# A change to a kernel

A Trainium2 kernel in raw Bass. Each change is traced through the code before it is run; then its result is given, and at the end why.

## The inputs

The reference program's inputs, by name, type and shape:

~~~text
L0_attn_x: float32 [8, 512, 256]
L0_attn_Wq: float32 [256, 256]
L0_attn_bq: float32 [256]
L0_attn_Wk: float32 [256, 256]
L0_attn_bk: float32 [256]
L0_attn_Wv: float32 [256, 256]
L0_attn_bv: float32 [256]
L0_attn_Wo: float32 [256, 256]
L0_attn_bo: float32 [256]
L0_ffn_w_gate: float32 [704, 256]
L0_ffn_w_up: float32 [704, 256]
L0_ffn_w_down: float32 [256, 704]
L1_attn_W_qkvz: float32 [256, 4096]
L1_attn_W_ba: float32 [256, 16]
L1_attn_conv_w: float32 [3072, 1, 4]
L1_attn_dt_bias: float32 [8]
L1_attn_A_log: float32 [8]
L1_attn_norm_weight: float32 [128]
L1_attn_W_out: float32 [1024, 256]
L1_ffn_fast_b: float32 [16, 16]
L1_ffn_w_fc: float32 [1024, 256]
L1_ffn_w_proj: float32 [256, 1024]
L1_ffn_u: float32 [1024, 16]
L1_ffn_v: float32 [16, 256]
L1_ffn_gate: float32 []
~~~

## The kernel

This version passes the check below. Parts that the changes do not touch are left out, as marked.

~~~python
from contextlib import ExitStack
import concourse.bass as bass
from concourse import mybir
from concourse.bass import ds
F32 = mybir.dt.float32
F32R = mybir.dt.float32r
I32 = mybir.dt.int32
BF16 = mybir.dt.bfloat16
ACT = mybir.ActivationFunctionType
ALU = mybir.AluOpType
AX = mybir.AxisListType
P = 128
B, N, D = 8, 512, 256
TPS = N // P
NT = B * TPS
DC = D // P
EPS_LN = 1e-5
BIG = 1e30
def row_to_all(v):
    return v.partition_broadcast(P)
def flat(ap):
    return ap.rearrange("p a b -> p (a b)")
class Stage:
    def __init__(self, nc, ctx, sems, name):
        self.nc, self.ctx, self.sems, self.name = nc, ctx, sems, name
    def sb(self, name, shape, dt=F32):
        return self.ctx.enter_context(self.nc.sbuf_tensor(f"{self.name}_{name}", shape, dt))
    def bank(self, name):
        return self.ctx.enter_context(self.nc.psum_tensor(f"{self.name}_{name}", [P, 512], F32))
    def sem(self, name):
        handle = self.nc.alloc_semaphore(name=f"{self.name}_{name}")
        self.sems.append(handle)
        return handle
# ... lines 34 to 37 left out
def attention(nc, sems, x, X, C, Wq, bq, Wk, bk, Wv, bv, Wo, bo):
    H = 16
    DK = D // H
    HS = 32
    GH = P // HS
# ... lines 43 to 49 stand in the diff
    AUG = DK
    RQ = 6
    RP = 4
    LAG = 2
    PAIRS = UNITS // 2
    HALF = P // 2
    with ExitStack() as ctx:
        st = Stage(nc, ctx, sems, "at")
        sb, bank, sem = st.sb, st.bank, st.sem
        ident = C["ident"]
        wq, wk = sb("wq", [P, DC, D]), sb("wk", [P, DC, D])
        wv, wo = sb("wv", [P, DC, D]), sb("wo", [P, DC, D])
        bqc, bkc, bqs = sb("bqc", [P, DC]), sb("bkc", [P, DC]), sb("bqs", [P, DC])
# ... lines 63 to 69 stand in the diff
        QS, KS = [sb(f"QS{i}", [P, W]) for i in range(2)], [sb(f"KS{i}", [P, W]) for i in range(2)]
        Vp = [sb(f"Vp{i}", [P, TPS, H, HS]) for i in range(2)]
        nm = [sb(f"nm{i}", [P, TPS, P]) for i in range(2)]
        PT = [sb(f"PT{i}", [P, GH, W]) for i in range(RP)]
# ... lines 74 to 76 left out
        OT = [sb(f"OT{i}", [P, DC, W]) for i in range(2)]
# ... lines 78 to 81 left out
        x_in = [sem(f"x_in{b}") for b in range(B)]
        w_in, b_in, o_in = sem("w_in"), sem("b_in"), sem("o_in")
        zero_done, const_step, id_done, iota_done = sem("zero_done"), sem("const_step"), sem("id_done"), sem("iota_done")
        m16_step, bias_step, ln_step, decay_done, qk_init = sem("m16_step"), sem("bias_step"), sem("ln_step"), sem("decay_done"), sem("qk_init")
        q_in, k_in = [sem(f"q_in{i}") for i in range(RQ)], [sem(f"k_in{i}") for i in range(RQ)]
        sum_out, rs_in, rs_out, rc_in = ([sem(f"{n}{i}") for i in range(2)] for n in ("sum_out", "rs_in", "rs_out", "rc_in"))
# ... lines 88 to 97 stand in the diff
        def at(s):
            return divmod(s, TPS)
        def has(u):
            return 0 <= u < UNITS
        def seq(b):
            return 0 <= b < B
        def ge(eng, s, n):
            if n > 0:
                eng.wait_ge(s, n)
        first, last = -4 * TPS, (UNITS + 3) * TPS
# ... lines 108 to 111 left out
        def set_of(s, i):
            return ring[(4 * (s - first) + i) % 3]
        with nc.Block() as block:
            @block.sync
            def _(sp):
# ... lines 117 to 127 left out
                sp.wait_ge(qk_init, 2 * RQ)
                for s in range(first, last):
                    u, k = at(s)
                    v = u + 3
                    if k == 1 and has(v) and v % 2 == 0:
# ... lines 133 to 139 stand in the diff
                            sp.wait_ge(ks_done, w + 1)
                            for j in range(GH):
                                o = i * HALF + j * DK
                                sp.dma_start(KT[lane(v + i)][j * HS:j * HS + DK, :], KS[w % 2][o:o + DK, :]).then_inc(k_in[lane(v + i)], 16)
# ... lines 144 to 166 left out
            def _(pool):
# ... lines 168 to 176 left out
                nc.gpsimd.affine_select(out=ident[:, :], in_=ident[:, :], compare_op=ALU.not_equal, fill=1.0,
                                        base=0, pattern=[[-1, P]], channel_multiplier=1).then_inc(id_done, 1)
# ... lines 179 to 181 left out
                nc.gpsimd.affine_select(out=maskb[:, :], in_=maskb[:, :], compare_op=ALU.is_ge, fill=-BIG,
                                        base=0, pattern=[[-1, P]], channel_multiplier=1).then_inc(id_done, 1)
                pool.wait_ge(id_done, 2)
                nc.gpsimd.tensor_copy(identb[:, :], ident[:, :]).then_inc(id_done, 1)
                nc.gpsimd.memset(mhalf[:, :], -0.5)
                for i in range(2):
                    nc.gpsimd.memset(nm[i][:, :, :], 0.0).then_inc(id_done, 1)
# ... lines 189 to 207 stand in the diff
                        ge(pool, y_done, 2 * (b - 1))
                        pool.wait_ge(x_in[b - 1], 16)
                        nc.gpsimd.tensor_tensor(xb[:, :, :], X[:, (b - 1) * TPS:b * TPS, :],
                                                bo_row[:, :].unsqueeze(1).broadcast_to([P, TPS, D]), ALU.add).then_inc(xb_done, 1)
                    if g == 2 and k == 1 and seq(b - 1):
                        pool.wait_ge(mv_done, b * TPS)
                        nc.gpsimd.tensor_scalar(rstd[:, :], mv[:, :, 1], EPS_LN, 1.0, ALU.add, ALU.mult).then_inc(eps_done, 1)
                        pool.wait_ge(eps_done, b)
                        nc.gpsimd.tensor_tensor(rstd[:, :], rstd[:, :], mhalf[:, :], ALU.pow).then_inc(rstd_done, 1)
# ... lines 217 to 225 stand in the diff
                for s in range(first, last):
                    u, k = at(s)
# ... lines 228 to 237 stand in the diff
                        if first_of_pair:
                            w, c = v // 2, v // 2 % DC
                            act.wait_ge(pq_mm, w + 1)
                            if w >= 2:
                                act.wait_ge(q_in[lane(v - 4)], 16 * GH * turn(v - 4))
# ... lines 243 to 250 left out
                    if k == 1 and has(u - 1):
# ... lines 252 to 256 left out
                        nc.scalar.copy(Ob[i1][:, :], psO[:, :]).then_inc(ob_done, 1)
                    if k == 3 and g == 0 and seq(b + 1):
                        act.wait_ge(xt_mm, 2 * (b + 1) + 1)
                        nc.scalar.copy(xT[:, 0, :], psM[:, :]).then_inc(xt_act, 1)
# ... lines 261 to 267 stand in the diff
                nc.vector.tensor_scalar(m16[:, :], m16i[:, :], float(AUG), None, ALU.is_equal).then_inc(m16_step, 1)
                dve.wait_ge(m16_step, 3)
# ... lines 270 to 288 stand in the diff
                        nc.vector.reciprocal(RS[w % 2][:, :], RS[w % 2][:, :]).then_inc(ri_done, 1)
                    if k == 2 and has(u - 2) and u % 2 == 1:
                        w = (u - 3) // 2
                        bw, cw = divmod(w, DC)
                        dve.wait_ge(rc_in[w % 2], 16 * 2 * GH * (w // 2 + 1))
# ... lines 294 to 351 left out
            def _(pe):
# ... lines 353 to 367 left out
                def project_out(bb, h):
                    for i in range(2):
                        t = 2 * h + i
                        for c in range(DC):
                            last_ = nc.tensor.matmul(psM[:, i * D:(i + 1) * D], OT[bb % 2][:, c, t * P:(t + 1) * P], wo[:, c, :],
                                                     start=c == 0, stop=c == DC - 1)
                    last_.then_inc(wo_mm, 1)
                for s in range(first, last):
                    u, k = at(s)
                    b, g = divmod(u, NG)
                    if has(u):
                        n = W - k * P
                        if k == 0:
# ... lines 381 to 394 stand in the diff
                        b3, c3 = divmod(v // 2, DC)
                        pe.wait_ge(xt_act, b3 + 1)
                        pe.wait_ge(xt_dve, b3 + 1)
                        ge(pe, v_done, 2 * min((u + 1) // NG + 1, B))
# ... lines 399 to 401 left out
                        for c in range(DC):
                            last_ = nc.tensor.matmul(psM[:, :], wq[:, c, c3 * P:(c3 + 1) * P], xT[:, c, :], start=c == 0, stop=c == DC - 1)
# ... lines 404 to 418 left out
                    if 0 <= s - LAG < SLOTS:
                        u1, k1 = at(s - LAG)
                        n = W - k1 * P
# ... lines 422 to 430 stand in the diff
                        last_.then_inc(pv_mm, 1)
                    v = u + 2
                    if has(v):
                        n = (k + 1) * P
                        if k == 0:
                            pe.wait_ge(q_in[lane(v)], 16 * GH * turn(v))
                            pe.wait_ge(k_in[lane(v)], 16 * GH * turn(v))
                        for p in range(2):
# ... lines 439 to 445 stand in the diff
                                                 start=True, stop=False)
                        for p in range(2):
                            for i in range(2):
                                last_ = nc.tensor.matmul(set_of(s, 2 + p)[:, i, k * P:n], identb[:, :], maskb[:, :], start=False, stop=True)
                            last_.then_inc(s_mm, 1)
                    if first_of_pair:
                        pe.wait_ge(qs_done, (u + 3) // 2 + 1)
                        for c in range(DC):
                            last_ = nc.tensor.matmul(psM[:, :], wk[:, c, c3 * P:(c3 + 1) * P], xT[:, c, :], start=c == 0, stop=c == DC - 1)
# ... lines 455 to 474 left out
    I = w_gate.shape[0]
# ... lines 476 to 487 left out
        sb, bank, sem = st.sb, st.bank, st.sem
        ident = C["ident"]
# ... lines 490 to 512 left out
        xg_ready, xq_ready, xt_mm, xt_out = sem("xg_ready"), sem("xq_ready"), sem("xt_mm"), sem("xt_out")
# ... lines 514 to 517 left out
        LAG = 2
# ... lines 519 to 759 left out
def delta_rule(nc, sems, X, C, W_qkvz, W_ba, conv_w, dt_bias, A_log, norm_weight, W_out):
    H, DK, CK = 8, P, 64
    CPT = P // CK
    NCH = N // CK
    CONVK = conv_w.shape[2]
    LEVELS = 6
    W = TPS * P
    HP = H // 2
    EPS = 1e-6
    G_, EG_, KF_, BETA_ = range(4)
    with ExitStack() as ctx:
        st = Stage(nc, ctx, sems, "gd")
        sb, bank, sem = st.sb, st.bank, st.sem
        ident = C["ident"]
# ... lines 774 to 778 left out
        nw_row = sb("nw_row", [P, DK])
        tab = sb("tab", [P, 4, NT, H])
# ... lines 781 to 791 stand in the diff
        gates = nc.dram_tensor("gates", (NT * H, P), F32, kind="Internal").ap()
        glast = nc.dram_tensor("glast", (NT * H, CPT), F32, kind="Internal").ap()
        bk = [[bank(f"bk{e}{i}") for i in range(4)] for e in E2]
        c_in, cst, mstep = sem("c_in"), sem("cst"), sem("mask_step")
        gxs, gxt_mm, gxt_out, ba_mm, ba_out = (sem(n) for n in ("gxs", "gxt_mm", "gxt_out", "ba_mm", "ba_out"))
        gchain, gact, gpe, gdve, gates_out, egl_in = (sem(n) for n in ("gate_dve", "gate_act", "gate_pe", "gate_rows",
                                                                       "gates_out", "egl_in"))
        with ExitStack() as tmp:
# ... lines 800 to 806 left out
            with nc.Block() as block:
# ... lines 808 to 823 left out
                @block.gpsimd
# ... lines 825 to 832 stand in the diff
                        act.wait_ge(gxt_mm, b * DC)
                        nc.scalar.copy(xs[:, :, :], X[:, ds(b * TPS, TPS), :]).then_inc(gxs, 1)
                        act.wait_ge(gxt_mm, b * DC + 1)
                        nc.scalar.copy(xT[:, 0, :], bk[0][0][:, :]).then_inc(gxt_out, 1)
# ... lines 837 to 852 left out
                def _(dve):
                    dve.wait_ge(cst, 4)
                    step = [0]
                    def mask(ins):
# ... lines 857 to 867 stand in the diff
                        for src, dst in ((ii, mU[l]), (jj, mL[l] if l < LEVELS - 1 else None)):
                            if dst is not None:
                                mask(nc.vector.tensor_scalar(m2[:, :], src[:, :], l, 1, ALU.logical_shift_right, ALU.bitwise_and))
                                mask(nc.vector.tensor_tensor(dst[:, :], m1[:, :], m2[:, :], ALU.mult))
# ... lines 872 to 940 left out
        K_, Q_, V_ = range(3)
        CV = (1, 0, 2)
        WCOL = (1, 0, 3, 2)
        PK, PQ_, PZ, PV = range(1, 5)
# ... lines 945 to 951 stand in the diff
        Y = [[sb(f"Y{e}{j}", [P, W]) for j in range(3)] for e in E2]
        TH = two("TH", [P, W])
        PQ = two("PQ", [P, TPS, CPT, 2, CK])
        kT, vT = two("kT", [P, W]), two("vT", [P, W])
        zth, zz = two("zth", [P, W]), two("zz", [P, TPS, DK])
# ... lines 957 to 964 stand in the diff
        y = sb("y", [P, TPS, D])
        stats, mv, rstd = sb("stats", [P, TPS, 6]), sb("mv", [P, TPS, 2]), sb("rstd", [P, TPS])
        def two_sems(*names):
            return [[sem(f"{n}{e}") for e in E2] for n in names]
# ... lines 969 to 979 left out
        xs_ready, xt_mm, xt_out, op_mm, y_done, st_done, mv_done, eps_done, rstd_done, ln_done = (
            sem(n) for n in ("xs_ready", "xt_mm", "xt_out", "op_mm", "y_done", "st_done", "mv_done", "eps_done", "rstd_done", "ln_done"))
        def cols(ap):
            return ap.unsqueeze(2).broadcast_to([P, TPS, P])
        def q_view(pq):
# ... lines 985 to 998 stand in the diff
                    body(b, b * HP + hp, hp * 2, (b, hp * 2 + 2), False)
# ... lines 1000 to 1007 left out
        with nc.Block() as block:
            @block.sync
            def _(sp):
                with sp.Fori(0, B) as b:
                    with sp.Fori(0, HP) as hp:
                        it = b * HP + hp
                        for e in E2:
                            h = hp * 2 + e
                            sp.wait_ge(proj_mm[e], it * 4)
# ... lines 1017 to 1024 stand in the diff
                    for e in E2:
                        pool.wait_ge(conv_done[e], it * 3)
# ... lines 1027 to 1039 stand in the diff
                        pool.nop(nofuse=True)
                        nc.gpsimd.tensor_copy(tk[e][:, :, :], tab[:, :, ds(b * TPS, TPS), ds(h0 + e, 1)].rearrange("p f t a -> p f (t a)"))
# ... lines 1042 to 1104 left out
            def _(act):
# ... lines 1106 to 1150 left out
                def pair(b, it, h0, nxt, last):
                    if last and nxt:
                        load_x(nxt[0])
                    for l in range(1, LEVELS):
                        if l == XT_LEVEL and last and nxt:
# ... lines 1156 to 1169 stand in the diff
                            nc.scalar.activation(KE[e][:, t, :], O[e][:, t, :], ACT.Square, accum_out=ms[:, e, t:t + 1]).then_inc(ms_done[e], 1)
                    for n in range(NCH):
                        t, c = n // CPT, n % CPT
                        q0 = (1 - c) * CK
# ... lines 1174 to 1197 left out
            def _(dve):
# ... lines 1199 to 1220 left out
                def front(it, done, heads, residual, after):
# ... lines 1222 to 1230 left out
                    for e in E2:
                        dve.wait_ge(ssk_done[e], it + 1)
                        dve.wait_ge(ms_done[e], it * TPS)
                        nc.vector.tensor_tensor(KK[e][:, :, :], tiles(bk[e][0]), cols(tk[e][:, KF_, :]), ALU.mult)
                        nc.vector.tensor_tensor(KE[e][:, :, :], tiles(bk[e][0]), cols(tk[e][:, EG_, :]), ALU.mult).then_inc(kk_done[e], 1)
                    dve.wait_ge(rk_done, it + 1)
                    for e in E2:
# ... lines 1238 to 1244 stand in the diff
                        dve.wait_ge(zth_done[e], it + 1)
                        nc.vector.scalar_tensor_tensor(flat(zz[e][:, :, :]), zth[e][:, :], 1.0, bk[e][2][:, :], ALU.add,
                                                       ALU.mult).then_inc(zz_done[e], 1)
                    for e in E2:
                        dve.wait_ge(nt_done[e], it + 1)
                        dve.wait_ge(ui_done[e], it + 1)
                        dve.nop(nofuse=True)
# ... lines 1252 to 1262 stand in the diff
                def pair(b, it, h0, nxt, last):
                    for l in range(1, LEVELS):
                        if l == XT_LEVEL and last and nxt:
                            x_out(nxt[0])
# ... lines 1267 to 1275 stand in the diff
                        if l == TV_LEVEL - 1:
                            for e in E2:
                                dve.wait_ge(tr_mm[e], it * 3 + 3)
                                nc.vector.tensor_tensor(VV[e][:, :, :], tiles(bk[e][2]), cols(rkinv[:, e, :]), ALU.mult).then_inc(vv_done[e], 1)
# ... lines 1280 to 1348 left out
            def _(pe):
# ... lines 1350 to 1355 left out
                def project(it, j, e, k):
                    if j == 0 and k == 0:
                        pe.wait_ge(w_in[e], it * 16 + 16)
                    ins = nc.tensor.matmul(bk[e][(0, 1, 2, 2)[j]][:, :], wh[e][:, k, WCOL[j] * DK:(WCOL[j] + 1) * DK], xT[:, k, :],
# ... lines 1360 to 1362 left out
                def transposes(it, j):
                    for e in E2:
                        pe.wait_ge(silu_done[e], it * 3 + j + 1)
                        for t in range(TPS):
                            src = q_tile(PQ[e], t) if j == Q_ else (kT if j == K_ else vT)[e][:, t * P:(t + 1) * P]
                            last = nc.tensor.transpose(bk[e][j][:, t * P:(t + 1) * P], src, ident[:, :])
                        last.then_inc(tr_mm[e], 1)
                def front(it, before):
                    transposes(it, K_)
# ... lines 1372 to 1380 stand in the diff
                        pe.wait_ge(ht_out[e], it)
                        for t in range(TPS):
                            for k in range(DC):
                                last = nc.tensor.matmul(bk[e][2][:, t * P:(t + 1) * P], xT[:, k, t * P:(t + 1) * P],
                                                        wh[e][:, k, 3 * DK:4 * DK], start=k == 0, stop=k == DC - 1)
                        last.then_inc(proj_mm[e], 1)
# ... lines 1387 to 1404 stand in the diff
                        for k in range(DC):
                            project(it, 3, e, k)
                def pair(b, it, h0, nxt, last):
                    for l in range(1, LEVELS):
                        if l == TV_LEVEL:
                            transposes(it, V_)
                        if l == XT_LEVEL and last and nxt:
                            for e in E2:
                                pe.wait_ge(vv_done[e], it + 1)
# ... lines 1414 to 1456 stand in the diff
                        r = slice(c * CK, (c + 1) * CK)
                        for e in E2:
                            if n == 0:
                                pe.wait_ge(kc_done[e], it + 1)
# ... lines 1461 to 1465 left out
                        for e in E2:
                            pe.wait_ge(w_done[e], it * NCH + n + 1)
                            pe.wait_ge(o1_done[e], it * NCH + n + 1)
                            nc.tensor.matmul(bk[e][3][:, DK:2 * DK], KK[e][r, t, :], V2[e][r, t, :], start=True, stop=True).then_inc(ds_mm[e], 1)
                        if c == CPT - 1:
# ... lines 1471 to 1481 stand in the diff
                        for e in E2:
                            pe.wait_ge(h_done[e], it + 1)
                            for t in range(TPS):
                                ins = nc.tensor.transpose(bk[e][2][:, t * P:(t + 1) * P], O[e][:, t, :], ident[:, :])
                            ins.then_inc(ht_mm[e], 1)
                        if last:
                            for e in E2:
                                pe.wait_ge(ht_out[e], it + 1)
                            for t in range(TPS):
                                for h in range(H):
                                    ins = nc.tensor.matmul(bk[t // 2][2][:, t % 2 * D:(t % 2 + 1) * D], hT[:, h, t * P:(t + 1) * P],
# ... lines 1493 to 1514 left out
    W = TPS * P
    with ExitStack() as ctx:
        st = Stage(nc, ctx, sems, "tf")
        sb, bank, sem = st.sb, st.bank, st.sem
        ident = C["ident"]
# ... lines 1520 to 1549 left out
        w_in, cst = sem("w_in"), sem("cst")
# ... lines 1551 to 1553 left out
        xg_ready, xt_mm, xt_out, xhi_done, xlo_done, t2_mm, t2_out, t2_hi, t2_done = (
            sem(n) for n in ("xg_ready", "xt_mm", "xt_out", "xhi_done", "xlo_done", "t2_mm", "t2_out", "t2_hi", "t2_done"))
# ... lines 1556 to 1754 left out
def build(nc, a, out, stages="ABCD"):
    sems = []
    with ExitStack() as ctx:
        X = ctx.enter_context(nc.sbuf_tensor("X", [P, NT, D], F32))
        C = {"ident": ctx.enter_context(nc.sbuf_tensor("ident", [P, P], F32))}
# ... lines 1760 to 1797 left out
~~~

## The check

Each version is built for the chip and then run in the instruction-level simulator with its race detector on. The run must end, and the outputs must be finite and agree with the reference within bounds. A version can fail by a data race, a semaphore race, a deadlock, NaN or inf, wrong values, a read of memory that it has not written, or a refusal by the build. The simulator fills memory that was never written with NaN and refuses most reads of bytes that still belong to an earlier tile. The race detector takes semaphore waits and drains, with what follows from them, as order. Queue order serves between TensorE's matmuls and transposes, except in the row-tile case below; on another engine it does not order a compute instruction's write after an earlier compute instruction's read, whatever the distance. It also counts as data races, when nothing orders them, two engines on one PSUM bank and 32-partition quadrant, reads included; two matmuls from different row tiles of one tiling mode into one bank and quadrant; and two Pool instructions in which different Q7 cores both read or both write the same 16 partitions, the cores being counted from each operand's start partition. A wait on an engine's compute instruction covers its earlier compute instructions. Most reads of SBUF or PSUM bytes last written under another tensor's name are refused, padding included.

## Change 1, to the kernel above

~~~diff
--- before.py
+++ after.py
@@ -43,7 +43,7 @@
     NG = H // GH
     SCALE = 1.0 / DK ** 0.5
     DECAY = 0.25
-    TOP = 3e38
+    LOW = -3e38
     W = TPS * P
     UNITS = B * NG
     SLOTS = UNITS * TPS
@@ -63,7 +63,7 @@
         bv_row, bo_row = sb("bv_row", [P, D]), sb("bo_row", [P, D])
         pid, m16i, m16, keep = sb("pid", [P, 1], I32), sb("m16i", [P, 1], I32), sb("m16", [P, 1]), sb("keep", [P, 1])
         identb, maskb = sb("identb", [P, P], BF16), sb("maskb", [P, P], BF16)
-        delta, dm = sb("delta", [P, W], I32), sb("dm", [P, W])
+        delta, ld, dm = sb("delta", [P, W], I32), sb("ld", [P, W]), sb("dm", [P, W])
         xT = sb("xT", [P, DC, W])
         QT = [sb(f"QT{i}", [P, W]) for i in range(RQ)]
         KT = [sb(f"KT{i}", [P, W]) for i in range(RQ)]
@@ -88,10 +88,10 @@
         oc_in = [[sem(f"oc_in{i}{j}") for j in range(2)] for i in range(2)]
         sums = nc.dram_tensor("sums", (2, 2 * GH, W), F32, kind="Internal").ap()
         inverse = nc.dram_tensor("inverse", (2, 2 * GH, W), F32, kind="Internal").ap()
-        (pq_mm, pk_mm, xt_mm, v_mm, wo_mm, nt_mm, s_mm, st_mm, pv_mm) = (
-            sem(n) for n in ("pq_mm", "pk_mm", "xt_mm", "v_mm", "wo_mm", "nt_mm", "s_mm", "st_mm", "pv_mm"))
-        (qs_done, ks_done, xt_act, xt_dve, v_done, max_done, q2_done, exp_done, pm_dve, pm_pool, ob_done, ri_done, ot_done) = (
-            sem(n) for n in ("qs_done", "ks_done", "xt_act", "xt_dve", "v_done", "max_done", "q2_done", "exp_done", "pm_dve",
+        (pq_mm, pk_mm, xt_mm, v_mm, wo_mm, nt_mm, s_mm, sta_mm, stb_mm, pv_mm) = (
+            sem(n) for n in ("pq_mm", "pk_mm", "xt_mm", "v_mm", "wo_mm", "nt_mm", "s_mm", "sta_mm", "stb_mm", "pv_mm"))
+        (qs_done, ks_done, xt_act, xt_dve, v_done, max_done, q2_done, add_done, expa_done, expb_done, sel_pool, pm_pool, ob_done, ri_done, ot_done) = (
+            sem(n) for n in ("qs_done", "ks_done", "xt_act", "xt_dve", "v_done", "max_done", "q2_done", "add_done", "expa_done", "expb_done", "sel_pool",
                              "pm_pool", "ob_done", "ri_done", "ot_done"))
         xb_done, y_done, st_done, mv_done, eps_done, rstd_done, ln_done = (
             sem(n) for n in ("xb_done", "y_done", "st_done", "mv_done", "eps_done", "rstd_done", "ln_done"))
@@ -133,7 +133,7 @@
                         w = v // 2
                         for i in range(2):
                             sp.wait_ge(qs_done, w + 1)
-                            ge(sp, st_mm, 2 * TPS * (v + i - RQ + 1))
+                            ge(sp, sta_mm, TPS * (v + i - RQ + 1))
                             for j in range(GH):
                                 o = i * HALF + j * DK
                                 sp.dma_start(QT[lane(v + i)][j * HS:j * HS + DK, :], QS[w % 2][o:o + DK, :]).then_inc(q_in[lane(v + i)], 16)
@@ -189,19 +189,23 @@
                 for i in range(2):
                     after(nc.gpsimd.memset(Vp[i][:, :, :, :], 0.0))
                     nc.gpsimd.memset(Vp[i][:, :, :, AUG:AUG + 1], 1.0).then_inc(id_done, 1)
-                pool.wait_ge(ln_step, 3)
+                pool.wait_ge(ln_step, 4)
                 nc.gpsimd.affine_select(out=dm[:, :], in_=dm[:, :], compare_op=ALU.is_ge, fill=0.0,
                                         base=0, pattern=[[1, W]], channel_multiplier=-1).then_inc(decay_done, 1)
-                pool.wait_ge(decay_done, 1)
+                nc.gpsimd.affine_select(out=ld[:, :], in_=ld[:, :], compare_op=ALU.is_ge, fill=LOW,
+                                        base=0, pattern=[[1, W]], channel_multiplier=-1).then_inc(decay_done, 1)
+                pool.wait_ge(decay_done, 2)
                 for s in range(first, last):
                     u, k = at(s)
                     b, g = divmod(u, NG)
-                    if has(u) and k < TPS - 1:
+                    if has(u):
                         n = W - k * P
-                        h0 = 2 if k == 0 else 0
-                        pool.wait_ge(exp_done, 2 * s + 2)
-                        nc.gpsimd.tensor_tensor(PT[s % RP][:, h0:GH, P:n], PT[s % RP][:, h0:GH, P:n],
-                                                dm[:, P:n].unsqueeze(1).broadcast_to([P, GH - h0, n - P]), ALU.mult).then_inc(pm_pool, 1)
+                        pool.wait_ge(expb_done, s + 1)
+                        nc.gpsimd.affine_select(out=PT[s % RP][:, 2:GH, 0:P], in_=PT[s % RP][:, 2:GH, 0:P], compare_op=ALU.is_ge, fill=0.0,
+                                                base=0, pattern=[[0, 2], [1, P]], channel_multiplier=-1).then_inc(sel_pool, 1)
+                        pool.wait_ge(sel_pool, s + 1)
+                        nc.gpsimd.tensor_tensor(PT[s % RP][:, 2:GH, 0:n], PT[s % RP][:, 2:GH, 0:n],
+                                                dm[:, 0:n].unsqueeze(1).broadcast_to([P, 2, n]), ALU.mult).then_inc(pm_pool, 1)
                     if g == 0 and k == 0 and seq(b - 1):
                         if b == 1:
                             pool.wait_ge(o_in, 4 * 16)
@@ -217,9 +221,11 @@
             @block.scalar
             def _(act):
                 act.wait_ge(ln_step, 1)
-                nc.scalar.activation(dm[:, :], dm[:, :], ACT.Ln).then_inc(ln_step, 1)
+                nc.scalar.activation(ld[:, :], ld[:, :], ACT.Ln).then_inc(ln_step, 1)
                 act.wait_ge(ln_step, 2)
-                nc.scalar.activation(dm[:, :], dm[:, :], ACT.Exp, scale=-DECAY).then_inc(ln_step, 1)
+                nc.scalar.mul(ld[:, :], ld[:, :], -DECAY).then_inc(ln_step, 1)
+                act.wait_ge(ln_step, 3)
+                nc.scalar.activation(dm[:, :], ld[:, :], ACT.Exp).then_inc(ln_step, 1)
                 act.wait_ge(b_in, 2 * 16)
                 nc.scalar.mul(bqs[:, :], bqc[:, :], SCALE).then_inc(bias_step, 1)
                 act.wait_ge(bias_step, 1)
@@ -228,10 +234,11 @@
                     b, g = divmod(u, NG)
                     if has(u):
                         n = W - k * P
-                        for p in range(2):
-                            act.wait_ge(st_mm, 2 * s + p + 1)
-                            ge(act, pv_mm, s - RP + 1)
-                            nc.scalar.activation(PT[s % RP][:, 2 * p:2 * p + 2, 0:n], set_of(s, p)[:, :, 0:n], ACT.Exp).then_inc(exp_done, 1)
+                        act.wait_ge(stb_mm, s + 1)
+                        ge(act, pv_mm, s - RP + 1)
+                        nc.scalar.activation(PT[s % RP][:, 2:GH, 0:n], set_of(s, 0)[:, :, 0:n], ACT.Exp).then_inc(expb_done, 1)
+                        act.wait_ge(add_done, s + 1)
+                        nc.scalar.activation(PT[s % RP][:, 0:2, 0:n], PT[s % RP][:, 0:2, 0:n], ACT.Exp).then_inc(expa_done, 1)
                     if k == 0:
                         v = u + 3
                         first_of_pair = has(v) and v % 2 == 0
@@ -261,7 +268,7 @@
             @block.vector
             def _(dve):
                 dve.wait_ge(iota_done, 2)
-                nc.vector.tensor_scalar(dm[:, :], delta[:, :], 1.0, None, ALU.max).then_inc(ln_step, 1)
+                nc.vector.tensor_scalar(ld[:, :], delta[:, :], 1.0, None, ALU.max).then_inc(ln_step, 1)
                 nc.vector.tensor_scalar(m16i[:, :], pid[:, :], HS - 1, None, ALU.bitwise_and).then_inc(m16_step, 1)
                 dve.wait_ge(m16_step, 1)
                 nc.vector.tensor_scalar(keep[:, :], m16i[:, :], float(AUG), None, ALU.is_lt).then_inc(m16_step, 1)
@@ -270,19 +277,17 @@
                 dve.wait_ge(zero_done, RQ)
                 for i in range(RQ):
                     nc.vector.tensor_scalar(KT[i][:, :], KT[i][:, :], m16[:, 0:1], None, ALU.subtract).then_inc(qk_init, 1)
-                dve.wait_ge(decay_done, 1)
+                dve.wait_ge(decay_done, 2)
                 dve.wait_ge(id_done, 7)
                 for s in range(first, last):
                     u, k = at(s)
                     b, g = divmod(u, NG)
                     if has(u):
                         n = W - k * P
-                        dve.wait_ge(exp_done, 2 * s + 2)
-                        nc.vector.scalar_tensor_tensor(PT[s % RP][:, :, 0:P], PT[s % RP][:, :, 0:P], TOP, dm[:, 0:P].unsqueeze(1).broadcast_to([P, GH, P]),
-                                                       ALU.min, ALU.mult).then_inc(pm_dve, 1)
-                        if k == 0:
-                            nc.vector.tensor_tensor(PT[s % RP][:, 0:2, P:n], PT[s % RP][:, 0:2, P:n],
-                                                    dm[:, P:n].unsqueeze(1).broadcast_to([P, 2, n - P]), ALU.mult).then_inc(pm_dve, 1)
+                        dve.wait_ge(sta_mm, s + 1)
+                        ge(dve, pv_mm, s - RP + 1)
+                        nc.vector.tensor_tensor(PT[s % RP][:, 0:2, 0:n], set_of(s, 1)[:, :, 0:n],
+                                                ld[:, 0:n].unsqueeze(1).broadcast_to([P, 2, n]), ALU.add).then_inc(add_done, 1)
                     if k == 3 and has(u - 1) and u % 2 == 0:
                         w = (u - 2) // 2
                         dve.wait_ge(rs_in[w % 2], 16 * (w // 2 + 1))
@@ -381,14 +386,15 @@
                             pe.wait_ge(q2_done, u + 1)
                         for p in range(2):
                             if p == 0:
-                                ge(pe, exp_done, 2 * s)
+                                ge(pe, add_done, s)
                             else:
                                 ge(pe, max_done, min(2 * (s + 7) + 1, 2 * SLOTS))
                             for i in range(2):
-                                r = slice((2 * p + i) * HS, (2 * p + i + 1) * HS)
+                                j = 2 * (1 - p) + i
+                                r = slice(j * HS, (j + 1) * HS)
                                 last_ = nc.tensor.matmul(set_of(s, p)[:, i, 0:n], KT[lane(u)][r, k * P:(k + 1) * P], QT[lane(u)][r, k * P:W],
                                                          start=True, stop=True)
-                            last_.then_inc(st_mm, 1)
+                            last_.then_inc(stb_mm if p == 0 else sta_mm, 1)
                     v = u + 3
                     first_of_pair = k == 0 and has(v) and v % 2 == 0
                     if first_of_pair:
@@ -422,9 +428,8 @@
                         if k1 == 0:
                             pe.wait_ge(v_done, 2 * (u1 // NG + 1))
                             ge(pe, ob_done, u1)
-                        pe.wait_ge(pm_dve, u1 * (TPS + 1) + k1 + 2)
-                        if k1 < TPS - 1:
-                            pe.wait_ge(pm_pool, u1 * (TPS - 1) + k1 + 1)
+                        pe.wait_ge(expa_done, s - LAG + 1)
+                        pe.wait_ge(pm_pool, s - LAG + 1)
                         for j in range(GH):
                             last_ = nc.tensor.matmul(psO[j * HS:(j + 1) * HS, k1 * P:W], Vp[u1 // NG % 2][:, k1, u1 % NG * GH + j, :],
                                                      PT[(s - LAG) % RP][:, j, 0:n], start=k1 == 0, stop=k1 == TPS - 1)
@@ -439,7 +444,7 @@
                             if p == 0:
                                 ge(pe, max_done, 2 * (s + 8))
                             else:
-                                ge(pe, exp_done, min(2 * s + 1, 2 * SLOTS))
+                                ge(pe, expb_done, min(s + 1, SLOTS))
                             for i in range(2):
                                 r = slice((2 * p + i) * HS, (2 * p + i + 1) * HS)
                                 nc.tensor.matmul(set_of(s, 2 + p)[:, i, 0:n], QT[lane(v)][r, k * P:(k + 1) * P], KT[lane(v)][r, 0:n],
@@ -781,11 +786,11 @@
         egl_row = sb("egl_row", [P, NT * H * CPT])
         HALF = NT * H // P
         ones = sb("ones", [P, CK])
-        maskc, identc = sb("maskc", [P, CK]), sb("identc", [P, CK])
-        jj, ii, jx = sb("jj", [P, CK], I32), sb("ii", [P, CK], I32), sb("jx", [P, CK], I32)
-        m1, m2 = sb("m1", [P, CK], I32), sb("m2", [P, CK], I32)
-        mU = [sb(f"mU{l}", [P, CK], I32) for l in range(LEVELS)]
-        mL = [sb(f"mL{l}", [P, CK], I32) for l in range(LEVELS - 1)]
+        maskc = sb("maskc", [P, P])
+        jj, ii, jx = sb("jj", [P, P], I32), sb("ii", [P, P], I32), sb("jx", [P, P], I32)
+        m1, m2 = sb("m1", [P, P], I32), sb("m2", [P, P], I32)
+        mU = [sb(f"mU{l}", [P, P], I32) for l in range(LEVELS)]
+        mL = [sb(f"mL{l}", [P, P], I32) for l in range(LEVELS - 1)]
         xs = sb("xs", [P, TPS, D])
         xT = sb("xT", [P, DC, W])
         mhalf = sb("mhalf", [P, 2 * TPS])
@@ -825,8 +830,14 @@
                 def _(pool):
                     nc.gpsimd.memset(ones[:, :], 1.0).then_inc(cst, 1)
                     nc.gpsimd.memset(mhalf[:, :], -0.5).then_inc(cst, 1)
-                    nc.gpsimd.iota(jj[:, :], pattern=[[0, CK]], base=0, channel_multiplier=1).then_inc(cst, 1)
-                    nc.gpsimd.iota(ii[:, :], pattern=[[1, CK]], base=0, channel_multiplier=0).then_inc(cst, 1)
+                    nc.gpsimd.iota(jj[:, :], pattern=[[0, P]], base=0, channel_multiplier=1).then_inc(cst, 1)
+                    nc.gpsimd.iota(ii[:, :], pattern=[[1, P]], base=0, channel_multiplier=0).then_inc(cst, 1)
+                    nc.gpsimd.memset(maskc[:, :], 0.0).then_inc(cst, 1)
+                    pool.wait_ge(cst, 5)
+                    nc.gpsimd.affine_select(out=maskc[:, :], in_=maskc[:, :], compare_op=ALU.is_ge, fill=-BIG,
+                                            base=0, pattern=[[1, P]], channel_multiplier=-1).then_inc(cst, 1)
+                    pool.wait_ge(cst, 6)
+                    nc.gpsimd.memset(maskc[0:CK, CK:P], -BIG).then_inc(cst, 1)
                 @block.scalar
                 def _(act):
                     with act.Fori(0, B) as b:
@@ -857,11 +868,7 @@
                         step[0] += 1
                         ins.then_inc(mstep, 1)
                         dve.wait_ge(mstep, step[0])
-                    mask(nc.vector.tensor_scalar(jj[:, :], jj[:, :], CK - 1, None, ALU.bitwise_and))
                     mask(nc.vector.tensor_tensor(jx[:, :], jj[:, :], ii[:, :], ALU.bitwise_xor))
-                    mask(nc.vector.tensor_scalar(identc[:, :], jx[:, :], 0, None, ALU.is_equal))
-                    mask(nc.vector.tensor_tensor(m1[:, :], ii[:, :], jj[:, :], ALU.is_lt))
-                    mask(nc.vector.tensor_scalar(maskc[:, :], m1[:, :], -BIG, None, ALU.mult))
                     for l in range(LEVELS):
                         mask(nc.vector.tensor_scalar(m1[:, :], jx[:, :], l, None, ALU.logical_shift_right))
                         mask(nc.vector.tensor_scalar(m1[:, :], m1[:, :], 1, None, ALU.is_equal))
@@ -945,7 +952,7 @@
         def two(name, shape, dt=F32):
             return [sb(f"{name}{e}", shape, dt) for e in E2]
         wh = two("wh", [P, DC, 4 * DK])
-        gb = two("gb", [P, TPS, CK])
+        gb = two("gb", [P, TPS, P])
         tk = two("tk", [P, 4, TPS])
         cwh = two("cwh", [P, 3, CONVK])
         eglh = two("eglh", [P, NCH])
@@ -957,8 +964,8 @@
         ssk, ssq, rk, rq, cc, cneg, rkinv, ra, fac, ms, t8 = (
             sb(n, [P, 2, TPS]) for n in ("ssk", "ssq", "rk", "rq", "cc", "cneg", "rkinv", "ra", "fac", "ms", "t8"))
         KK, KE, VV = two("KK", [P, TPS, DK]), two("KE", [P, TPS, DK]), two("VV", [P, TPS, DK])
-        NTm, AT = two("NT", [P, TPS, CK]), two("AT", [P, TPS, CK])
-        U, L, ZS = two("U", [P, TPS, CK]), two("L", [P, TPS, CK]), two("ZS", [P, TPS, CK])
+        NTm, AT = two("NT", [P, TPS, P]), two("AT", [P, TPS, P])
+        U, L, ZS = two("U", [P, TPS, P]), two("L", [P, TPS, P]), two("ZS", [P, TPS, P])
         V2, O = two("V2", [P, TPS, DK]), two("O", [P, TPS, DK])
         S = two("S", [P, DK])
         hT = sb("hT", [P, H, W])
@@ -985,14 +992,13 @@
             return flat(pq[:, :, :, :, :].rearrange("p t c s n -> p (t c) (s n)")).rearrange("p (t m) -> p t m", t=TPS)[:, :, CK:CK + P]
         def q_tile(pq, t):
             return flat(pq[:, t, :, :, :].rearrange("p c s n -> p (c s) n"))[:, CK:CK + P]
+        def kc_view(pq):
+            v = flat(pq[:, :, :, :, :].rearrange("p t c s n -> p (t c) (s n)")).rearrange("p (t s n) -> p t s n", t=TPS, n=CK)
+            return v[:, :, 0:2 * CPT:2 * CPT - 1, :]
         def tiles(b_):
             return b_[:, :].rearrange("p (t n) -> p t n", t=TPS)
-        def chunks(b_):
-            return b_[:, 0:TPS * CK].rearrange("p (t n) -> p t n", t=TPS)
-        def rows(c):
-            return slice(c * CK, (c + 1) * CK)
         def wide(m):
-            return m[:, :].unsqueeze(1).broadcast_to([P, TPS, CK])
+            return m[:, :].unsqueeze(1).broadcast_to([P, TPS, P])
         def pairs(eng, body):
             with eng.Fori(0, B - 1) as b:
                 with eng.Fori(0, HP - 1) as hp:
@@ -1017,8 +1023,7 @@
                             sp.dma_start(wh[e][:, :, :], Wq4[:, :, ds(h * 4 * DK, 4 * DK)]).then_inc(w_in[e], 16)
                             sp.wait_ge(at_done[e], it)
                             src = gates4[ds(b, 1), ds(h, 1), :, :].rearrange("a c t n -> (a c t) n")
-                            for c in range(CPT):
-                                sp.dma_start(gb[e][rows(c), :, :], src[:, rows(c)].partition_broadcast(CK)).then_inc(gb_in[e], 16)
+                            sp.dma_start(gb[e][:, :, :], src.partition_broadcast(P)).then_inc(gb_in[e], 16)
             @block.gpsimd
             def _(pool):
                 def prepare(b, it, h0):
@@ -1027,13 +1032,13 @@
                         pool.nop(nofuse=True)
                         nc.gpsimd.tensor_copy(cwh[e][:, :, :], cw[:, :, ds(h0 + e, 1), :].rearrange("p j a k -> p j (a k)")).then_inc(cwh_ready[e], 1)
                     for e in E2:
-                        pool.wait_ge(gb_in[e], it * CPT * 16 + CPT * 16)
+                        pool.wait_ge(gb_in[e], it * 16 + 16)
                         nc.gpsimd.tensor_tensor(gb[e][:, :, :], gb[e][:, :, :], wide(maskc), ALU.add).then_inc(gbm_done[e], 1)
                     for e in E2:
                         pool.wait_ge(vk_mm[e], it * 2)
                         pool.nop(nofuse=True)
-                        nc.gpsimd.tensor_copy(U[e][:, :, :], wide(identc))
-                        nc.gpsimd.tensor_copy(L[e][:, :, :], wide(identc)).then_inc(ui_done[e], 1)
+                        nc.gpsimd.tensor_copy(U[e][:, :, :], wide(ident))
+                        nc.gpsimd.tensor_copy(L[e][:, :, :], wide(ident)).then_inc(ui_done[e], 1)
                     for e in E2:
                         pool.wait_ge(s_done[e], it * NCH)
                         pool.wait_ge(o_done[e], it * TPS)
@@ -1156,14 +1161,13 @@
                             x_out(nxt[0])
                         for e in E2:
                             act.wait_ge(z_mm[e], it * LEVELS + l + 1)
-                            nc.scalar.copy(ZS[e][:, :, :], chunks(bk[e][3])).then_inc(zs_done[e], 1)
+                            nc.scalar.copy(ZS[e][:, :, :], tiles(bk[e][3])).then_inc(zs_done[e], 1)
                         if l == 1:
                             tanh(it, V_)
                     for e in E2:
                         act.wait_ge(vk_mm[e], it * 2 + 2)
-                        for c in range(CPT):
-                            done = nc.scalar.copy(PQ[e][:, :, c, c, :], chunks(bk[e][1 - c]))
-                        done.then_inc(kc_done[e], 1)
+                        nc.scalar.copy(kc_view(PQ[e]),
+                                       bk[e][1][:, :].rearrange("p (t c n) -> p t c n", t=TPS, c=CPT)).then_inc(kc_done[e], 1)
                     def squares(t):
                         for e in E2:
                             act.wait_ge(o_done[e], it * TPS + t + 1)
@@ -1238,7 +1242,7 @@
                         dve.wait_ge(e_done[e], it + 1)
                         dve.wait_ge(gq_mm[e], it * 2 + 1)
                         for t in range(TPS):
-                            last = nc.vector.scalar_tensor_tensor(NTm[e][:, t, :], bk[e][3][:, t * CK:(t + 1) * CK], cneg[:, e, t:t + 1],
+                            last = nc.vector.scalar_tensor_tensor(NTm[e][:, t, :], bk[e][3][:, t * P:(t + 1) * P], cneg[:, e, t:t + 1],
                                                                   gb[e][:, t, :], ALU.mult, ALU.mult)
                         last.then_inc(nt_done[e], 1)
                     for e in E2:
@@ -1252,11 +1256,11 @@
                         nc.vector.copy_predicated(U[e][:, :, :], wide(mU[0]), NTm[e][:, :, :])
                         dve.wait_ge(z_mm[e], it * LEVELS + 1)
                         dve.nop(nofuse=True)
-                        nc.vector.copy_predicated(L[e][:, :, :], wide(mL[0]), chunks(bk[e][3])).then_inc(u_done[e], 1)
+                        nc.vector.copy_predicated(L[e][:, :, :], wide(mL[0]), tiles(bk[e][3])).then_inc(u_done[e], 1)
                     after()
                     for e in E2:
                         dve.wait_ge(gq_mm[e], it * 2 + 2)
-                        nc.vector.tensor_tensor(AT[e][:, :, :], chunks(bk[e][1]), gb[e][:, :, :], ALU.mult).then_inc(at_done[e], 1)
+                        nc.vector.tensor_tensor(AT[e][:, :, :], tiles(bk[e][1]), gb[e][:, :, :], ALU.mult).then_inc(at_done[e], 1)
                     for s in range(1, CONVK):
                         for e in E2:
                             tap(it, V_, e, s)
@@ -1267,9 +1271,9 @@
                         for e in E2:
                             dve.wait_ge(y_mm[e], it * (LEVELS - 1) + l)
                             dve.nop(nofuse=True)
-                            ins = nc.vector.copy_predicated(U[e][:, :, :], wide(mU[l]), chunks(bk[e][0]))
+                            ins = nc.vector.copy_predicated(U[e][:, :, :], wide(mU[l]), tiles(bk[e][0]))
                             if l < LEVELS - 1:
-                                ins = nc.vector.copy_predicated(L[e][:, :, :], wide(mL[l]), chunks(bk[e][1]))
+                                ins = nc.vector.copy_predicated(L[e][:, :, :], wide(mL[l]), tiles(bk[e][1]))
                             ins.then_inc(u_done[e], 1)
                         if l == 1:
                             silu(it, V_)
@@ -1372,9 +1376,8 @@
                     for e in E2:
                         pe.wait_ge(s_done[e], it * NCH)
                         for t in range(TPS):
-                            for c in range(CPT):
-                                k_c = kT[e][:, t * P + c * CK:t * P + (c + 1) * CK]
-                                last = nc.tensor.matmul(bk[e][3][rows(c), t * CK:(t + 1) * CK], k_c, k_c, start=True, stop=True)
+                            k_t = kT[e][:, t * P:(t + 1) * P]
+                            last = nc.tensor.matmul(bk[e][3][:, t * P:(t + 1) * P], k_t, k_t, start=True, stop=True)
                         last.then_inc(gq_mm[e], 1)
                     before()
                     for e in E2:
@@ -1387,18 +1390,14 @@
                     transposes(it, Q_)
                     for e in E2:
                         pe.wait_ge(nt_done[e], it + 1)
-                        pe.nop(nofuse=True)
                         for t in range(TPS):
-                            for c in range(CPT):
-                                last = nc.tensor.matmul(bk[e][3][rows(c), t * CK:(t + 1) * CK], NTm[e][rows(c), t, :], identc[rows(c), :],
-                                                        start=True, stop=True)
+                            last = nc.tensor.transpose(bk[e][3][:, t * P:(t + 1) * P], NTm[e][:, t, :], ident[:, :])
                         last.then_inc(z_mm[e], 1)
                     for e in E2:
                         pe.wait_ge(ssq_done[e], it + 1)
                         for t in range(TPS):
-                            for c in range(CPT):
-                                last = nc.tensor.matmul(bk[e][1][rows(c), t * CK:(t + 1) * CK], kT[e][:, t * P + c * CK:t * P + (c + 1) * CK],
-                                                        q_tile(PQ[e], t)[:, rows(c)], start=True, stop=True)
+                            last = nc.tensor.matmul(bk[e][1][:, t * P:(t + 1) * P], kT[e][:, t * P:(t + 1) * P], q_tile(PQ[e], t),
+                                                    start=True, stop=True)
                         last.then_inc(gq_mm[e], 1)
                     for e in E2:
                         pe.wait_ge(zz_done[e], it + 1)
@@ -1414,43 +1413,30 @@
                             x_in(nxt[0])
                         for e in E2:
                             pe.wait_ge(u_done[e], it * LEVELS + l)
-                            pe.nop(nofuse=True)
                             for t in range(TPS):
-                                for c in range(CPT):
-                                    ins = nc.tensor.matmul(bk[e][3][rows(c), t * CK:(t + 1) * CK], NTm[e][rows(c), t, :], L[e][rows(c), t, :],
-                                                           start=True, stop=True)
+                                ins = nc.tensor.matmul(bk[e][3][:, t * P:(t + 1) * P], NTm[e][:, t, :], L[e][:, t, :], start=True, stop=True)
                             ins.then_inc(z_mm[e], 1)
                         for e in E2:
                             pe.wait_ge(zs_done[e], it * (LEVELS - 1) + l)
                             if l == 1:
                                 pe.wait_ge(kk_done[e], it + 1)
                                 pe.wait_ge(at_done[e], it + 1)
-                            pe.nop(nofuse=True)
                             for t in range(TPS):
-                                for c in range(CPT):
-                                    ins = nc.tensor.matmul(bk[e][0][rows(c), t * CK:(t + 1) * CK], ZS[e][rows(c), t, :], U[e][rows(c), t, :],
-                                                           start=True, stop=True)
+                                ins = nc.tensor.matmul(bk[e][0][:, t * P:(t + 1) * P], ZS[e][:, t, :], U[e][:, t, :], start=True, stop=True)
                             if l < LEVELS - 1:
                                 for t in range(TPS):
-                                    for c in range(CPT):
-                                        ins = nc.tensor.matmul(bk[e][1][rows(c), t * CK:(t + 1) * CK], U[e][rows(c), t, :], ZS[e][rows(c), t, :],
-                                                               start=True, stop=True)
+                                    ins = nc.tensor.matmul(bk[e][1][:, t * P:(t + 1) * P], U[e][:, t, :], ZS[e][:, t, :], start=True, stop=True)
                             ins.then_inc(y_mm[e], 1)
                     if last and nxt:
                         pe.wait_ge(xt_out, (nxt[0] + 1) * DC)
                     for e in E2:
                         pe.wait_ge(u_done[e], it * LEVELS + LEVELS)
                         pe.wait_ge(vv_done[e], it + 1)
-                        pe.nop(nofuse=True)
                         for t in range(TPS):
-                            for c in range(CPT):
-                                ins = nc.tensor.matmul(bk[e][2][rows(c), t * P:(t + 1) * P], U[e][rows(c), t, :], VV[e][rows(c), t, :],
-                                                       start=True, stop=True)
+                            ins = nc.tensor.matmul(bk[e][2][:, t * P:(t + 1) * P], U[e][:, t, :], VV[e][:, t, :], start=True, stop=True)
                         ins.then_inc(vk_mm[e], 1)
                         for t in range(TPS):
-                            for c in range(CPT):
-                                ins = nc.tensor.matmul(bk[e][1 - c][:, t * CK:(t + 1) * CK], KE[e][rows(c), t, :], U[e][rows(c), t, :],
-                                                       start=True, stop=True)
+                            ins = nc.tensor.matmul(bk[e][1][:, t * P:(t + 1) * P], KE[e][:, t, :], U[e][:, t, :], start=True, stop=True)
                         ins.then_inc(vk_mm[e], 1)
                     for n in range(NCH):
                         t, c = n // CPT, n % CPT
@@ -1471,11 +1457,7 @@
                             for e in E2:
                                 if t >= 1:
                                     pe.wait_ge(o_done[e], it * TPS + t)
-                                    pe.nop(nofuse=True)
-                                for c_ in range(CPT):
-                                    ins = nc.tensor.matmul(bk[e][2][rows(c_), 0:DK], AT[e][rows(c_), t, :], V2[e][rows(c_), t, :],
-                                                           start=True, stop=True)
-                                ins.then_inc(oi_mm[e], 1)
+                                nc.tensor.matmul(bk[e][2][:, 0:DK], AT[e][:, t, :], V2[e][:, t, :], start=True, stop=True).then_inc(oi_mm[e], 1)
                         if nxt:
                             project(it + 1, n // 4, n % 4 // 2, n % 2)
                     def heads_out():
~~~

### Trace

1. The diff, hunk by hunk.
 - Constants: `TOP` goes, `LOW = -3e38` comes. New SBUF `ld` [128,512], 2 KiB per partition.
 - Semaphores: `st_mm` splits into `sta_mm`/`stb_mm`; `exp_done`, `pm_dve` become `add_done`, `expa_done`, `expb_done`, `sel_pool`.
 - SP: QT reuse waits on `sta_mm`.
 - Pool: masks `dm` and `ld`; per slot selects and multiplies PT heads 2..3.
 - ACT: Ln, mul and Exp through `ld`; per slot exp of heads 2..3 from PSUM `set_of(s, 0)`, then in-place exp of heads 0..1.
 - DVE: per slot adds `ld` to `set_of(s, 1)` into PT heads 0..1.
 - PE: head order swapped, ring waits changed from `exp_done` to `add_done`/`expb_done`, PV waits changed.
 - Delta stage: masks, `gb`, NT, AT, U, L, ZS widen from 64 to 128 columns; `identc` goes; `maskc` is built on Pool; `gb_in` counts one DMA per head; `kc_view`; 64-row matmuls become 128-row ones; PE nops go.

2. Setup chain. DVE writes `ld` (`ln_step` 1), ACT Ln (2), mul (3), Exp into `dm` (4). Pool waits `ln_step` 4, so its in-place select of `ld` follows the last ACT read of it. `decay_done` reaches 2, and DVE waits for 2 before its first add. The semaphore tuple has 15 names against 15 strings. This closes.

3. Values. Heads 0..1: score plus `ld`, with -3e38 under the diagonal; a score of ordinary size leaves a finite sum whose exp is 0. Heads 2..3: can exp overflow above the causal limit and meet a 0 in `dm` as inf times 0? The select with `pattern=[[0, 2], [1, P]], channel_multiplier=-1` replaces every element with x < p by 0.0 first, and `pool.wait_ge(sel_pool, s + 1)` stands between. This closes. The operands are legal: DVE reads one PSUM and one SBUF tensor, and Pool touches only SBUF.

4. PT reuse. DVE and ACT both wait `pv_mm` s-3 before writing `PT[s % 4]`, so the PV of slot s-4 is over. PV of slot s-2 waits `expa_done` s-1 and `pm_pool` s-1. Both count one per slot, so they cover slot s-2. This closes.

5. Cycles. ACT slot s needs `stb_mm` s+1 from the start of PE slot s, then `add_done` s+1 from DVE slot s, which needs `sta_mm` s+1. PE's second prepass tile needs `expb_done` s+1, which ACT raises before it waits for the add. No cycle appears in the printed lines.

6. The PSUM ring in the steady state. `set_of(s, i)` is `ring[(4 * (s - first) + i) % 3]`, so number the tiles m = 4s+i; tiles with equal m modulo 3 share banks.
 - (s,0) follows (s-1,1), which DVE's add reads: `ge(pe, add_done, s)` covers it.
 - (s,1) follows (s-1,2), a prepass tile: `max_done` 2(s+7)+1 covers it.
 - (s,2) follows (s-1,3): `max_done` 2(s+8).
 - (s,3) follows (s,0), which ACT reads: `expb_done` s+1.
 While all four tiles exist, this closes. At s = 50, for example, tile 201 follows tile 198 = (49,2), and the wait is 115 = 2·57+1.

7. Does it hold at the tail, where the prepass has stopped? NG = 4, UNITS = 32, SLOTS = 128. The prepass runs for `has(u + 2)`, so up to u = 29, s = 119. Tiles (s,2) and (s,3) do not exist for s = 120..127.
 - s = 120: (120,1) is m = 481, after 478 = (119,2); the wait is 255, and that maximum is number 2·127+1 = 255. Closed.
 - s = 121: m = 485; 482 would be (120,2), absent; 479 = (119,3). The wait is min(257, 256) = 256. Closed.
 - s = 122: m = 489; 486 = (121,2) absent; 483 = (120,3) absent; 480 = (120,0). So `set_of(122, 1)` has the very banks of `set_of(120, 0)`, which ACT reads in `PT[s % RP][:, 2:GH, 0:n], set_of(s, 0)` at slot 120.

8. What orders PE's write (122,1) after that ACT read, `expb_done` 121?
 - At slot 122, `ge(pe, add_done, 122)` reports DVE's add of slot 121. That add waited `sta_mm` 122 and `pv_mm` 118, neither of which implies ACT's exp at slot 120.
 - `max_done` is clamped to 256, already reached with slot 119's prepass.
 - PE's last PV before this point, at s = 121, waited `expa_done` 120 and `pm_pool` 120, which cover slots up to 119. ACT's exp of slot 120 comes after `expa` of slot 119.
 - `ge(pe, ob_done, u1)` at k1 = 0 was last met at slot 118 with u1 = 29. The next is slot 122's own PV, behind the matmul in question.
 - `ge(pe, expb_done, ...)` sits under `has(v)`, last executed at s = 119 with value 120: slots up to 119.
 The removed line was `ge(pe, exp_done, 2 * s)`: at s = 122 it asked for 244, covering both exps of slots 0..121, the slot-120 read included. `add_done` counts only the other half.

9. Could an unprinted wait close it? Lines 404 to 418 on PE and 294 to 351 on DVE are left out. The printed ACT increments around slots 120 and 121 are `expb_done`, `expa_done` and the Ob copy at k = 1, whose consumer through SP and `rc_in` comes later (DVE at k = 2, u odd). No printed wait carries slot 120's exp to PE in time.

10. The same happens at (124,1) over (122,0): PV at slot 123 covers `expa` only through slot 121. (123,1) over (121,0) is covered by slot 122's `ob_done` 30, which ACT raises at slot 121 after its exp. In the pair (122,1)/(120,0) the PE writers are also different row tiles, rows 0..63 against 64..127, on one bank; the Trainium skill's PSUM page leaves their order to software.

11. Delta stage, masks. `jx >> l == 1` for l ≤ 5 is false wherever bit 6 differs, so `mU`/`mL` are zero across chunks. `maskc` keeps column ≥ partition, and `memset(maskc[0:CK, CK:P], -BIG)` removes the cross-chunk quarter, so `gb`, NT and AT are block diagonal once exponentiated. `cst` waits 5 and 6 order the three Pool writes. `ident` is [128,128] and already this stage's transpose operand.

12. Delta stage, the rest. `kc_view` takes blocks 0 and 3 of four (0:4:3), the same places as `[c, c]` before. `gb_in` waits it·16+16 against one DMA per trip. V2 has both halves written when c = 1. PE waits now precede full 128-row matmuls, which complete in program order. Banks 0, 1 and 3 are written after `kk_done`, `at_done`, `ssq_done`, `nt_done` and `zs_done`. About 16 KiB of growth; the total cannot be formed from the printed lines. No fault seen.

13. Weighing. One fault stands: in the last unordered slots PE writes ring banks that ACT may still be reading, with no semaphore path between. A detector that works from order rather than timing meets it on every schedule. The forecast is a data race on PSUM at slot 122 of the attention stage.

Verdict before the run: it fails with a data race (chance of passing: 6 in 100).

### Result

The version failed with a data race.

~~~text
PsumBankConflict: PSUM bank conflict (core 0): PE WRITE(at_ring1) and the earlier Activation READ(at_ring1) both use PSUM bank 2, partitions 0-31, and nothing orders them: the earlier instruction is Activation instruction #314 and engine PE is only synchronized with Activation instructions through #313.
Prior Instruction I-2383 : ACT Activation wait:S[at_pv_mm]>=117 out=[dt.float32@at_PT0_set+1024:[[2048, 128], [1, 1024]]] in=[dt.float32@at_ring1_set:[[1024, 128], [1, 1024]], 0, 1, 0] func=ActivationFunctionType.Exp  update:S[at_expb_done]++1
Current Instruction I-7346 :  PE Matmult wait:S[at_max_done]>=256 out=[dt.float32@at_ring1_set:[[1024, 128], [1, 256]]] in=[dt.float32@at_QT0_set+256:[[512, 32], [1, 256]], dt.float32@at_KT0_set+256:[[512, 32], [1, 128]]] start_tensor_calc=True stop_tensor_calc=True tile_size=(32, 128) tile_position=(0, 0) 
~~~

## Trying a fix

Steps 7 and 8 found this. The `pv_mm` wait of 117 marks ACT's slot 120, and `at_QT0` at offset 256 with 256 columns marks PE's slot 122; PE is ordered only through ACT #313. The `p == 1` write needs `expb_done` through slot s-2, which also mends step 10's pair.

~~~diff
--- before.py
+++ after.py
@@ -390,4 +390,5 @@
                             else:
                                 ge(pe, max_done, min(2 * (s + 7) + 1, 2 * SLOTS))
+                                ge(pe, expb_done, s - 1)
                             for i in range(2):
                                 j = 2 * (1 - p) + i
~~~

At slot s the new wait for s-1 covers ACT's PSUM read of slot s-2, the last user of those banks in the tail, and through `stb_mm` the other row tile's writes. Before slot 122 an earlier `expb_done` wait already implies it, and it names only past slots, so no cycle arises and no space is added. The risk is a second fault in the widened delta stage, whose left-out lines cannot be checked. Chance of passing: 82 in 100.

The patched version passed the check.

The run confirms the cause: one wait ends the race, and no second fault showed in the widened delta stage. The patched version was not run on a chip. The patch cures the fault, since PE now waits for ACT's read of the banks it overwrites, and it keeps the whole change. It gives up only the unsafe overlap at the tail; at slots 123 and 127 `ob_done` already gave that order.

## Why change 1 failed

Two engines on one PSUM bank and quadrant need an order between them; the rule comes from the message and the Trainium skill's PSUM page. In the passing kernel `ge(pe, exp_done, 2 * s)` gave it, for it counted both exps of every earlier slot. By that page an overlap on a chip raises `PSUM_COLLISION` and mostly gives the colliding reads wrong data, so a run on a chip could go wrong (not run).

The trace in hindsight. The deciding steps are 7 and 8, and they hold. The result settles step 9's doubt about the left-out lines: none of them ordered PE after slot 120's exp. Steps 11 and 12 rest partly on left-out lines; the patched version's pass is consistent with them in the simulator.

Step 10's row-tile remark is no second fault: PE's `add_done` wait for 122 implies `sta_mm` 122, raised after the matmuls of (120,0). By the printed waits (125,1) over (123,0) and (126,1) over (124,0) were open as well as (124,1) over (122,0) (not run). The added wait covers them.

To carry over. When one completion count shared by a ring's readers is split per reader, walk the slots after another user of the ring stops, and check that each bank's actual last reader is still waited for, directly or through another wait.
